# A change to a kernel

A Trainium2 kernel in raw Bass. Each change is traced through the code before it is run; then its result is given, and at the end why.

## The inputs

From the reference program:

~~~python
kernel_name = 'mk_lm_tower_d1_tok_ids4096_r4_ade688'
~~~

The reference program's inputs, by name, type and shape:

~~~text
x: int32 [16, 512]
L0_tok_W: float32 [1024, 4100]
L0_tok_b: float32 [1024]
L0_attn_Win: float32 [128, 1024]
L0_attn_bin: float32 [128]
L0_attn_ln1_w: float32 [4, 128]
L0_attn_ln1_b: float32 [4, 128]
L0_attn_phz_re: float32 [4, 128]
L0_attn_phz_im: float32 [4, 128]
L0_attn_lc_re: float32 [4, 128]
L0_attn_lc_im: float32 [4, 128]
L0_attn_sc_lin: float32 [4, 128]
L0_attn_ln2_w: float32 [4, 128]
L0_attn_ln2_b: float32 [4, 128]
L0_attn_W1: float32 [4, 512, 128]
L0_attn_b1: float32 [4, 512]
L0_attn_W2: float32 [4, 128, 512]
L0_attn_b2: float32 [4, 128]
L0_attn_lnl_w: float32 [128]
L0_attn_lnl_b: float32 [128]
L0_attn_Wout: float32 [1024, 128]
L0_attn_bout: float32 [1024]
L0_ffn_W: float32 [1024, 1024]
L0_ffn_bias: float32 [1024]
L0_ffn_A: float32 [16, 16, 1024]
L0_ffn_Bf: float32 [16, 1024, 16]
L0_ffn_coeffs: float32 [16]
L0_ffn_scales: float32 [16]
~~~

## The kernel

This version passes the check below. Parts that the changes do not touch are left out, as marked.

~~~python
import concourse.bass as bass
from concourse import mybir
from contextlib import ExitStack
P = 128
ABSMAX = bass.bass_isa.ReduceOp.absmax
VOCAB, DIM, DFF, DEPTH = 1024, 128, 512, 4
NSEQ, SEQ = 16, 512
ORDER = 4
EXP = 16 * 16
TILES = NSEQ * SEQ // P
TPS = SEQ // P
STEPS = 2 * TPS
ROUNDS = NSEQ // 2
ROWS = ORDER * (VOCAB + 1)
HALF = ROWS // 2
WIDE = VOCAB + DIM
RING = 2 * STEPS
# ... lines 18 to 29 left out
GATHERS = [
# ... lines 31 to 35 left out
    [[(4, 1)], [(5, 0), (3, 3), (4, 2)]],
    [[(5, 1)], [(6, 0), (4, 3), (5, 2), (6, 1)]],
# ... lines 38 to 71 stand in the diff
    f32, f16, bf16, i32 = mybir.dt.float32, mybir.dt.float16, mybir.dt.bfloat16, mybir.dt.int32
    u32 = mybir.dt.uint32
    ALU, ACT, AX = mybir.AluOpType, mybir.ActivationFunctionType, mybir.AxisListType
    HV = VOCAB // 2
    VC = VOCAB // P
    FC = DFF // P
    KC = EXP // P
    ctx = ExitStack()
    with ctx:
# ... lines 81 to 84 left out
        def sem(name):
            return ctx.enter_context(nc.semaphore(name))
# ... lines 87 to 97 left out
        we = sb("we", [P, VC, 2, VOCAB], f16)
# ... lines 99 to 103 left out
        G = sb("G", [P, RING, WIDE])
# ... lines 105 to 111 left out
        fg = sb("fg", [P, FC, SEQ])
# ... lines 113 to 116 left out
        AR = sb("AR", [P, 3 * VOCAB])
        tokb_row = sb("tokb_row", [P, WIDE])
        h2 = [AR[:, 0:VOCAB], AR[:, VOCAB:2 * VOCAB]]
        ez = AR[:, 2 * VOCAB:3 * VOCAB]
        ezT = [sb("ezT0", [P, 2, VOCAB], f16), sb("ezT1", [P, 2, VOCAB], f16)]
        oh = sb("oh", [P, HV])
# ... lines 123 to 129 left out
        TC = pb("TC", [P, SEQ])
        TF = pb("TF", [P, SEQ])
# ... lines 132 to 151 stand in the diff
        wof = bias_row
        weff = we[:, :, :, :].rearrange("p v h o -> p (v h o)").bitcast(f32).rearrange("p (v o) -> p v o", v=VC)
        wsum = [FO, FW]
        def S(n, w=DEPTH):
# ... lines 156 to 163 left out
        dmax, dmaxp, wpart = S(92, 3), S(96, 3), S(100, 4)
        bmax = S(104, 1)
# ... lines 166 to 174 stand in the diff
        s_mT, s_md, s_mo, s_mx = (sem(n) for n in ("max_turned", "max_diagonal", "max_spread", "max_known"))
        s_cp = [sem("comb_products_out0"), sem("comb_products_out1")]
        s_const = sem("consts")
        s_idx2 = sem("idx_offset")
        s_dv = sem("dve_setup")
        s_lo_chain = sem("vector_setup_chain")
        s_pl = sem("pool_setup")
        s_turns = sem("late_cos_sin")
        s_rad = sem("radius")
        s_pmag = sem("magnitude")
        s_winc, s_winp, s_winT, s_bpp, s_bp = (sem(n) for n in (
            "win_centred", "win_transposed", "win_t_copied", "bp_product", "bp_done"))
        s_ptp, s_pte, s_ptt, s_ptr = (sem(n) for n in (
            "ptab_product", "ptab_evacuated", "ptab_turned", "ptab_rows"))
        s_ptd = [sem("ptab_out0"), sem("ptab_out1")]
        s_ptl = sem("ptab_out_last")
        s_b1m, s_bom, s_lom = sem("b1_product"), sem("bo_product"), sem("lora_product")
        s_lbs, s_lad, s_max = sem("lora_b_weighted"), sem("lora_added"), sem("wmax_part")
        s_hi, s_lo, s_whi, s_wlo = sem("w_hi"), sem("w_lo"), sem("dense_hi"), sem("dense_lo")
        s_fill = sem("g_filled")
# ... lines 195 to 201 stand in the diff
            "stats", "meanvar", "vareps", "rstd", "z", "zT", "x", "rot", "scan", "prod", "y", "yT", "h"))
        f_st, f_mv, f_ve, f_rs, f_z, f_zT, f_zh, f_zl, f_f1, f_g, f_f2, f_y, f_yT, f_h = (sem("ffn_" + n) for n in (
            "stats", "meanvar", "vareps", "rstd", "z", "zT", "zh", "zl", "f1", "g", "f2", "y", "yT", "h"))
        l_nm = sem("last_shift")
        l_st, l_mv, l_ve, l_rs, l_z, l_zT, l_zh, l_zl = (sem("last_" + n) for n in (
            "stats", "meanvar", "vareps", "rstd", "z", "zT", "zh", "zl"))
        e_wo, e_h2, e_st, e_mv, e_ve, e_rs, e_z, e_zh, e_zl, e_T, e_mm, e_out = (sem("end_" + n) for n in (
            "wo", "h2", "stats", "meanvar", "vareps", "rstd", "z", "zh", "zl", "turned", "mm", "out"))
        s_out = [sem("out_dma0"), sem("out_dma1")]
        s_out_b = sem("out_dma_second_half")
        def after(eng, s, v):
            if not (isinstance(v, int) and v <= 0):
                eng.wait_ge(s, v)
        def held(eng, v):
            return v if isinstance(v, int) else eng.to_reg(v)
        class Round:
# ... lines 218 to 225 left out
            def end_mm(self, k):
                return 0 <= STEPS * (self.n - 1) + k - 1 < TILES
            def end_late(self, k):
                return 0 <= STEPS * (self.n - 1) + k - 2 < TILES
            def tiles(self, plan):
                got = [(STEPS * (self.n + 1) + j, q) for j, q in plan]
                return [(t, q) for t, q in got if t < TILES]
            def gathers(self, k, part):
# ... lines 234 to 243 stand in the diff
                plan = (STATS_FIRST if self.n == 0 else STATS)[k]
                return [t for t in (STEPS * (self.n + 1) + j for j in plan) if t < TILES]
# ... lines 246 to 249 left out
            def at(self, table, k, part=None):
                got = table.get(k, ([], [], []) if part is not None else []) if self.first else []
                return got if part is None or not self.first else got[part]
# ... lines 253 to 259 left out
        def _(sp):
            tokv = tok_w.rearrange("(v p) j -> p v j", p=P)
            def block_in(b):
                for half in range(2):
                    if b >= 2:
                        sp.wait_ge(s_ptp, 2 * (b - 2) + half + 1)
                    sp.dma_start(wblk[b % 2][half], tokv[:, 4 * half:4 * half + 4, 512 * b:512 * b + 512]).then_inc(s_wblk[b % 2][half], 16)
            sp.dma_start(idx_sb[:, :, :], idx).then_inc(s_idx, 16)
            sp.dma_start(tokb_row[:, 0:VOCAB], tok_b.partition_broadcast(P)).then_inc(s_tb, 16)
            sp.dma_start(par[:, :], cols).then_inc(s_par, 16)
            sp.dma_start(win_sb, win).then_inc(s_win, 16)
            sp.dma_start(bin_row[:, :], bin_.partition_broadcast(P)).then_inc(s_rows, 16)
            sp.dma_start(w1f, w1t).then_inc(s_w1, 16)
# ... lines 273 to 301 stand in the diff
                    sp.dma_start(comb_lo[rows, 0:VOCAB], tok_wt[rows, :]).then_inc(s_cw[q], 16)
                else:
                    sp.dma_start(comb_hi[rows.start - HALF:rows.stop - HALF, 0:VOCAB], tok_wt[rows, :]).then_inc(s_cw[q], 16)
            for q, n in COPY_ORDER:
# ... lines 306 to 316 stand in the diff
            rounds(sp, body)
            sp.wait_ge(s_out[0], 16 * TILES // 2)
            sp.wait_ge(s_out[1], 16 * TILES // 2)
            sp.wait_ge(s_out_b, 16 * TILES)
            for b in range(2):
                sp.wait_ge(s_ptd[b], 64)
            sp.wait_ge(s_ptl, 16)
            sp.wait_ge(s_cp[0], 16 * 7)
            sp.wait_ge(s_cp[1], 16 * 4)
# ... lines 326 to 328 left out
        def _(pool):
# ... lines 330 to 332 left out
            nc.gpsimd.memset(tokb_row[:, VOCAB:WIDE], 0.0).then_inc(s_one, 1)
# ... lines 334 to 341 left out
            def tokens(t, q):
                if q == 0:
                    pool.wait_ge(s_fill, t + 1)
                after(pool, s_g[t % STEPS], 64 * (t // STEPS) + 16 * q)
                gather(G[:, t % RING, 0:VOCAB], tok_wt, idx_sb[:, t, q:q + 1], s_g[t % STEPS])
            def projected(t, q):
                last = ((q + 1) * (VOCAB + 1) - 1) // 512
                pool.wait_ge(s_ptd[0], 16 * min(last // 2 + 1, 4))
                pool.wait_ge(s_ptd[1], 16 * min((last + 1) // 2, 4))
                if last == 8:
# ... lines 352 to 358 stand in the diff
                    pool.wait_ge(s_fill, t + 1)
                for n in (0, 1) if q < 2 else (2, 3):
                    pool.wait_ge(s_cw[n], 64)
# ... lines 362 to 368 stand in the diff
                else:
                    gather(G[:, t % RING, :], comb_hi, idx_hi[:, t, q - 2:q - 1], s_g[t % STEPS])
# ... lines 371 to 375 left out
            def rstd(n, tiles, mvsem, vesem, rssem, v, at=0):
                q = slice(at, at + tiles)
                pool.wait_ge(mvsem, v + 1)
                nc.gpsimd.tensor_tensor(ve[n][:, q], mv[n][:, q, 1], eps_t[:, 0:tiles], ALU.add).then_inc(vesem, 1)
                pool.wait_ge(vesem, v + 1)
                nc.gpsimd.tensor_tensor(rs[n][:, q], ve[n][:, q], mhalf[:, 0:tiles], ALU.pow).then_inc(rssem, 1)
# ... lines 382 to 390 left out
            def body(r):
                p = r.p
                for k in range(STEPS):
# ... lines 394 to 401 stand in the diff
                                    projected(t, q)
                        for t, q in r.gathers(k, part):
                            if t < 2 * STEPS:
                                continue
                            if t < 3 * STEPS and q < 2:
                                tokens(t, q)
                                if part == T:
# ... lines 409 to 450 left out
        def _(act):
            def fill(slot):
                nc.scalar.activation(G[:, slot, :], tokb_row[:, :], ACT.Copy).then_inc(s_fill, 1)
            act.wait_ge(s_tb, 16)
            act.wait_ge(s_one, 1)
            for t in range(TPS):
                fill(t)
            act.wait_ge(s_winp, 1)
# ... lines 459 to 468 stand in the diff
            def high(dst, src, n):
                nc.scalar.activation(dst, src, ACT.Identity, scale=wsc[:, n:n + 1]).then_inc(s_hi, 1)
            def rows_copied(b):
                act.wait_ge(s_ptt, b + 1)
                if b >= 2:
                    act.wait_ge(s_ptd[b % 2], 16 * (b // 2))
                    act.wait_ge(s_cp[b % 2], 16 * (b // 2 + (2 if b in (6, 8) else 0)))
# ... lines 476 to 496 stand in the diff
                act.wait_ge(s_ptp, 2 * b + 2)
                if b >= 2:
                    act.wait_ge(s_ptt, b - 1)
                nc.scalar.activation(ptT[b % 2][:, 0:n], FO[:, HV * (b % 2):HV * (b % 2) + n], ACT.Identity, bias=bp4).then_inc(s_pte, 1)
                if b >= 1:
                    rows_copied(b - 1)
                if b == 8:
                    rows_copied(8)
            def weights_high():
                act.wait_ge(s_scaled, 1)
# ... lines 507 to 513 stand in the diff
                nc.scalar.activation(we[:, LORA_ORDER[i], 0, :], wsum[i % 2][:, :], ACT.Identity, scale=wsc[:, 0:1]).then_inc(s_whi, 1)
            def body(r):
                p = r.p
                for k in range(STEPS):
                    u, uf, tau, L, Lf = STEPS * p + k, STEPS * p + k - 1, STEPS * (p - 1) + k, k // 2, (k - 1) % STEPS // 2
                    def x_conv():
# ... lines 520 to 525 stand in the diff
                        weights_high()
                        table_block(0)
                        table_block(1)
                    if r.ffn(k):
                        act.wait_ge(f_zT, uf + 1)
                        after(act, f_f1, 4 * uf)
# ... lines 532 to 538 stand in the diff
                        after(act, l_zT, 2 * (p - 1) + k)
# ... lines 540 to 543 left out
                    def last_high():
# ... lines 545 to 547 left out
                        nc.scalar.activation(lzh[k][:, :], TC[:, :], ACT.Copy, scale=ZUP).then_inc(l_zh, 1)
                    if r.last(k) and not r.ffn_first(k):
                        last_high()
                    def refill():
                        if r.end(k) and tau + RING < TILES:
                            act.wait_ge(e_h2, tau + 1)
# ... lines 554 to 559 stand in the diff
                                last_high()
                            act.wait_ge(f_f1, 4 * uf + c + 1)
                            after(act, f_f2, uf)
                            nc.scalar.activation(fg[:, c, :], F1[c % 2][:, :], ACT.Silu, bias=b1p[:, FC * Lf + c:FC * Lf + c + 1],
                                                 scale=wds[:, 1:2]).then_inc(f_g, 1)
                    def end_high():
                        act.wait_ge(e_T, tau + 1)
                        after(act, e_mm, 2 * tau - 2)
                        nc.scalar.activation(ezT[k % 2][:, 0, :], FW[:, :], ACT.Copy, scale=ZUP).then_inc(e_zh, 1)
                    if r.end(k) and not (k == 0 or r.ffn_first(k)):
                        end_high()
                    if r.ffn(k):
# ... lines 572 to 588 stand in the diff
        @block.tensor
        def _(pe):
# ... lines 591 to 597 left out
            turn(FO, win_sb, VC).then_inc(s_winp, 1)
            pe.wait_ge(s_winT, 1)
            pe.wait_ge(s_par, 16)
# ... lines 601 to 603 left out
            def bias_products():
                pe.wait_ge(s_w1, 16)
# ... lines 606 to 610 left out
                pe.wait_ge(s_wo, 16)
# ... lines 612 to 615 left out
            def turn_block(b):
# ... lines 617 to 619 left out
                else:
                    pe.wait_ge(s_ptr, b - 1)
                at = HV * (b % 2)
                if b < 8:
                    turn(FW[:, at:at + HV], ptT[b % 2], 4).then_inc(s_ptt, 1)
# ... lines 625 to 627 left out
            def table_half(i):
# ... lines 629 to 640 left out
                last.then_inc(s_ptp, 1)
# ... lines 642 to 645 left out
            def direct(s):
                pe.wait_ge(s_bp, 1)
# ... lines 648 to 656 stand in the diff
                        turn(F1[half], G[:, tile, HV * half:HV * half + HV], 4).then_inc(s_dT, 1)
                    for half in range(2):
                        n = 2 * tile + half
                        pe.wait_ge(s_dc, n + 1)
                        for v in range(4):
                            last = mm(TC[:, P * t:P * t + P], GT[half][:, P * v:P * v + P], winT[:, 4 * half + v, :],
                                      start=half == 0 and v == 0, stop=half == 1 and v == 3)
                        last.then_inc(s_dp, 1)
            def turn_max(src):
                nc.tensor.transpose(F1[0][0:3, 0:P], src, ident[:, :]).then_inc(s_mT, 1)
            def spread_max(n):
                pe.wait_ge(s_md, n)
                mm(F1[1][:, 0:3], lzn[0:3, 0:P], dg[0:3, 0:3], start=True, stop=True).then_inc(s_mo, 1)
            bias_products()
            direct(0)
            def split3(dst, wh, wl, ah, al, start, stop):
                mm(dst, wh, ah, start=start, stop=False)
                mm(dst, wl, ah, start=False, stop=False)
# ... lines 675 to 681 stand in the diff
                    pe.wait_ge(s_pte, 9)
                    pe.wait_ge(s_ptr, 9)
                else:
                    pe.wait_ge(s_wlo, i - 1)
                for n in range(2):
                    o = slice(n * HV, n * HV + HV)
# ... lines 688 to 691 left out
            def body(r):
                p = r.p
                for k in range(STEPS + 1 if r.n == ROUNDS else STEPS):
                    u, uf, tau, Lf = STEPS * p + k, STEPS * p + k - 1, STEPS * (p - 1) + k, (k - 1) % STEPS // 2
                    def project():
                        s, t = k // TPS, k % TPS
                        pe.wait_ge(l_zl, 2 * (p - 1) + s + 1)
                        if tau == 0:
                            pe.wait_ge(s_wlo, VC)
                        after(pe, e_zh, tau)
                        after(pe, e_zl, tau)
                        for n in range(2):
                            o = slice(n * HV, n * HV + HV)
# ... lines 705 to 707 left out
                        last.then_inc(e_wo, 1)
# ... lines 709 to 714 stand in the diff
                        after(pe, f_h, uf)
                        turn(TF, fz, TPS).then_inc(f_zT, 1)
                    def z_last():
# ... lines 718 to 723 left out
                        else:
                            pe.wait_ge(c_h, u)
                        turn(TC, lzn, TPS).then_inc(l_zT, 1)
                    def end_half(n, v0=0, v1=VC):
                        tp = tau - 1
                        o = slice(n * HV, n * HV + HV)
                        if v0 == 0:
                            if n == 0:
                                if r.n == 1 and k == 1:
                                    pe.wait_ge(s_wlo, VC)
# ... lines 734 to 779 left out
                    if r.first and k == 0:
                        pe.wait_ge(s_max, 2)
# ... lines 782 to 789 left out
                    def set_up(part):
                        for i in r.at(HALVES, k, part):
                            table_half(i)
                        for i in r.at(LORA, k, part):
# ... lines 794 to 799 stand in the diff
                        up(0)
# ... lines 801 to 820 left out
                    if r.layers:
# ... lines 822 to 824 left out
                        turn(TC, cy, TPS).then_inc(c_yT, 1)
                    if dense:
                        end_half(1, 0, 1)
# ... lines 828 to 833 stand in the diff
                        z_end()
                        if dense:
                            end_half(1, 3)
                    elif dense:
                        end_half(1, 1)
                    set_up(2)
# ... lines 840 to 846 stand in the diff
            V = nc.vector
            done = [0]
            def chain(ins):
                done[0] += 1
                ins.then_inc(s_lo_chain, 1)
                dve.wait_ge(s_lo_chain, done[0])
            dve.wait_ge(s_idx, 16)
# ... lines 854 to 857 left out
            dve.wait_ge(s_par, 16)
# ... lines 859 to 861 left out
            dve.wait_ge(s_win, 16)
# ... lines 863 to 886 left out
            def largest_known(n, dst):
                dve.wait_ge(s_mT, n)
                chain(V.tensor_reduce(dg[0:3, 3:4], F1[0][0:3, 0:P], AX.X, ALU.max))
                V.tensor_scalar(dg[0:3, 0:3], ident[0:3, 0:3], dg[0:3, 3:4], None, ALU.mult).then_inc(s_md, 1)
                dve.wait_ge(s_mo, n)
                chain(V.tensor_copy(dst, F1[1][:, 0:3]))
                V.nop().then_inc(s_mx, 1)
# ... lines 894 to 972 left out
            def tile_stats(t):
                dve.wait_ge(s_g[t % STEPS], 64 * (t // STEPS + 1))
                n = t % STEPS
                for q in range(2):
                    last = V.bn_stats(st["i"][:, n, 6 * q:6 * q + 6], G[:, t % RING, q * HV:q * HV + HV])
                last.then_inc(i_st, 1)
                dve.wait_ge(s_const, 2)
                dve.wait_ge(i_st, t + 1)
                V.bn_aggr(mv["i"][:, n, :], st["i"][:, n, :]).then_inc(i_mv, 1)
            for t in range(TPS):
                tile_stats(t)
            def body(r):
                p = r.p
                for k in range(r.steps()):
                    u, uf, tau, L, Lf = STEPS * p + k, STEPS * p + k - 1, STEPS * (p - 1) + k, k // 2, (k - 1) % STEPS // 2
# ... lines 988 to 1025 left out
                    if r.first and k == 1:
# ... lines 1027 to 1031 left out
                        for t in range(TPS, STEPS):
                            tile_stats(t)
                    if layers and k < 2:
                        v = 2 * p + k
                        if r.first:
                            dve.wait_ge(s_dp, STEPS * (k + 1))
# ... lines 1038 to 1047 stand in the diff
                            slot = TPS * k + t
                            at = (STEPS * p + slot) % RING
                            row = TC[:, P * t:P * t + P] if r.first else G[:, at, VOCAB:WIDE]
# ... lines 1051 to 1095 left out
                    def ones():
                        dve.wait_ge(s_lom, VC)
                        V.memset(ez[:, 0:1], 1.0).then_inc(s_dv, 1)
# ... lines 1099 to 1110 left out
                    def lora_sum(i):
                        v, acc = LORA_ORDER[i], wsum[i % 2][:, :]
                        dve.wait_ge(s_weff, 16 * VC // 2)
                        dve.wait_ge(s_lom, i + 1)
                        if v > 0:
                            V.tensor_tensor(acc, weff[:, v, :], acc, ALU.add).then_inc(s_lad, 1)
                        else:
                            chain(V.tensor_tensor(acc, weff[:, 0, :], acc, ALU.add))
                            V.scalar_tensor_tensor(out=acc, in0=bias_row, scalar=ident[:, 0:1], in1=acc,
                                                   op0=ALU.mult, op1=ALU.add).then_inc(s_lad, 1)
                    def lora_low(i):
                        v, acc = LORA_ORDER[i], wsum[i % 2][:, :]
# ... lines 1123 to 1146 stand in the diff
                        chain(V.scalar_tensor_tensor(out=t1[:, 0:1], in0=dmax[:, 0:1], scalar=2.0, in1=t1[:, 0:1], op0=ALU.mult, op1=ALU.add))
                        chain(V.tensor_tensor(wmax[:, 0:1], t1[:, 0:1], bmax, ALU.max))
                        scale(0)
                    def out_half():
                        tp = tau - 1
                        dve.wait_ge(e_mm, 2 * tp + 1)
                        hb = h2[(k - 1) % 2][:, 0:HV]
                        V.scalar_tensor_tensor(out=hb, in0=FO[:, 0:HV], scalar=wds[:, 0:1], in1=hb, op0=ALU.mult, op1=ALU.add).then_inc(e_out, 1)
                    def conv_sum():
# ... lines 1156 to 1162 stand in the diff
                            back()
                        low_halves(False, True)
                        if r.end_mm(k):
                            out_half()
                        for t in r.stats_at(k)[:-1]:
                            tile_stats(t)
# ... lines 1169 to 1179 left out
                    else:
                        if end:
                            end_sum()
                        if r.first and k in (2, 3):
                            doubled(SEQ // 2, cm2, sm2, k, k + 1)
                            V.nop().then_inc(s_turns, 1)
                        if r.first and k == 0:
                            weights_prepared()
                            largest_known(1, wmax)
# ... lines 1189 to 1200 stand in the diff
                        if end:
                            end_z()
                        if r.ffn_first(k):
# ... lines 1204 to 1210 stand in the diff
                        if r.end_mm(k):
                            out_half()
                        if layers:
                            conv_sum()
# ... lines 1215 to 1233 stand in the diff
           L0_attn_b1, L0_attn_W2, L0_attn_b2, L0_attn_lnl_w, L0_attn_lnl_b, L0_attn_Wout, L0_attn_bout, L0_ffn_W,
           L0_ffn_bias, L0_ffn_A, L0_ffn_Bf, L0_ffn_coeffs, L0_ffn_scales):
# ... lines 1236 to 1267 left out
    ptab = nc.dram_tensor("ptab", (ROWS, DIM), mybir.dt.float32, kind="Internal").ap()
    comb_lo = nc.dram_tensor("comb_lo", (HALF, WIDE), mybir.dt.float32, kind="Internal").ap()
    comb_hi = nc.dram_tensor("comb_hi", (HALF, WIDE), mybir.dt.float32, kind="Internal").ap()
# ... lines 1271 to 1273 left out
~~~

## The check

Each version is built for the chip and then run in the instruction-level simulator with its race detector on. The run must end, and the outputs must be finite and agree with the reference within bounds. A version can fail by a data race, a semaphore race, a deadlock, NaN or inf, wrong values, a read of memory that it has not written, or a refusal by the build. The simulator fills memory that was never written with NaN and refuses most reads of bytes that still belong to an earlier tile. The race detector takes semaphore waits and drains, with what follows from them, as order. Queue order serves between TensorE's matmuls and transposes, except in the row-tile case below; on another engine it does not order a compute instruction's write after an earlier compute instruction's read, whatever the distance. It also counts as data races, when nothing orders them, two engines on one PSUM bank and 32-partition quadrant, reads included; two matmuls from different row tiles of one tiling mode into one bank and quadrant; and two Pool instructions in which different Q7 cores both read or both write the same 16 partitions, the cores being counted from each operand's start partition. A wait on an engine's compute instruction covers its earlier compute instructions. Most reads of SBUF or PSUM bytes last written under another tensor's name are refused, padding included.

## Change 1, to the kernel above

~~~diff
--- before.py
+++ after.py
@@ -38,34 +38,24 @@
     [[(5, 3)], [(7, 0), (6, 2), (7, 1), (6, 3)]],
 ]
 EARLY_TOKENS = [
-    [[], [(0, 0), (1, 0)]],
-    [[(2, 0)], [(3, 0), (0, 1), (1, 1), (2, 1), (3, 1), (0, 2), (1, 2)]],
-    [[(2, 2)], [(3, 2), (0, 3), (1, 3), (2, 3), (3, 3)]],
-    [[(4, 0)], [(5, 0), (6, 0), (7, 0)]],
-    [[(4, 1)], [(5, 1), (6, 1), (7, 1)]],
-    [[(4, 2)], [(5, 2), (6, 2), (7, 2)]],
-    [[(4, 3)], [(5, 3), (6, 3), (7, 3)]],
-    [[], []],
-]
-EARLY_PROJECTED = [
     [[], []],
     [[], []],
-    [[], [(0, 0), (1, 0), (2, 0), (3, 0)]],
-    [[], [(0, 1), (1, 1), (2, 1), (3, 1)]],
-    [[], [(0, 2), (1, 2), (2, 2), (3, 2)]],
-    [[], [(0, 3), (1, 3), (2, 3), (3, 3)]],
-    [[], [(4, 0), (5, 0), (6, 0), (7, 0)]],
-    [[(4, 1)], [(5, 1), (6, 1), (7, 1), (4, 2), (5, 2), (6, 2), (7, 2)]],
+    [[(0, 0)], [(1, 0), (2, 0), (3, 0), (0, 1)]],
+    [[(1, 1)], [(2, 1), (3, 1), (0, 2), (1, 2)]],
+    [[(2, 2)], [(3, 2), (0, 3), (1, 3), (2, 3), (3, 3)]],
+    [[(4, 0)], [(5, 0), (6, 0), (7, 0), (4, 1), (5, 1)]],
+    [[(6, 1)], [(7, 1), (4, 2), (5, 2), (6, 2), (4, 3), (5, 3)]],
+    [[(7, 2)], [(6, 3), (7, 3)]],
 ]
-LATE_PROJECTED = [[(-4, 3)], [(-3, 3), (-2, 3), (-1, 3)]]
 STATS = [[-2, -1], [], [], [0], [1], [2], [3], [4, 5]]
-STATS_FIRST = [[], [], [], [0, 1], [2, 3], [], [], [4, 5]]
-HALVES = {0: ([0, 1], [], [2, 3]), 1: ([4, 5], [], [6, 7]), 2: ([8], [9], [10, 11]), 3: ([12], [13], [14, 15, 16, 17])}
-BLOCKS = {2: [4, 5], 3: [6, 7, 8]}
+STATS_FIRST = [[], [], [], [], [], [0, 1], [2, 3], [4, 5]]
+HALVES = {0: ([], [], [0, 1, 2, 3]), 1: ([4, 5], [], [6, 7]), 2: ([8], [], [9, 10, 11]), 3: ([12], [], [13, 14, 15]), 4: ([16], [], [17])}
+BLOCKS = {1: [2, 3], 2: [4, 5], 3: [6, 7], 4: [8]}
+DIRECT = {(0, 5): [8, 9], (0, 6): [10, 11], (1, 0): [12, 13, 14, 15]}
 COPY_ORDER = [(q, n) for q in (2, 3, 0, 1) for n in range(4)]
-LORA = {5: ([], [0], [1]), 6: ([], [2], [3]), 7: ([4, 5], [6], [7])}
-LORA_EARLY = {6: [0, 1], 7: [4, 5]}
-LORA_LATE = {6: [2, 3], 7: [6, 7]}
+LORA = {5: ([], [], [0, 1]), 6: ([], [2], [3, 4]), 7: ([], [5], [6, 7])}
+LORA_EARLY = {(0, 6): [0, 1], (0, 7): [3, 4], (1, 0): [6, 7]}
+LORA_MID = {6: [2], 7: [5]}
 LORA_ORDER = [1, 2, 3, 4, 5, 6, 7, 0]
 def program(nc, idx, tok_wt, tok_w, cols, tok_b, win, bin_, w1t, w2t, woutt, bout, ffn_wt, ffn_bias,
             lora_a, lora_bt, out, ptab, comb_lo, comb_hi):
@@ -132,20 +122,22 @@
         F1 = [pb("F1a", [P, SEQ]), pb("F1b", [P, SEQ])]
         FO = pb("FO", [P, VOCAB])
         FW = pb("FW", [P, VOCAB])
-        wblk = [[we[:, 4 * b + 2 * n:4 * b + 2 * n + 2, :, :].rearrange("p a b c -> p (a b c)").bitcast(f32).rearrange("p (v j) -> p v j", v=4)
-                 for n in range(2)] for b in range(2)]
+        spare = G[:, RING - TPS:RING, :].rearrange("p t c -> p (t c)")
+        wblk = [[we[:, 4 + 2 * n:6 + 2 * n, :, :].rearrange("p a b c -> p (a b c)").bitcast(f32).rearrange("p (v j) -> p v j", v=4)
+                 for n in range(2)],
+                [spare[:, 4 * HV * n:4 * HV * n + 4 * HV].rearrange("p (v j) -> p v j", v=4) for n in range(2)]]
         wtail = sb("wtail", [P, VC, ORDER])
         dg = sb("dg", [P, 4])
-        GT = [AR[:, HV * n:HV * n + HV] for n in range(2)]
+        GT = [fg[:, n, :] for n in range(2)]
         ptT = [AR[:, VOCAB + HV * n:VOCAB + HV * n + HV] for n in range(2)]
-        pt_rows = [AR[:, 2 * VOCAB + HV * n:2 * VOCAB + HV * n + HV].rearrange("p (t d) -> p t d", t=4) for n in range(2)]
+        pt_rows = [AR[:, HV * n:HV * n + HV].rearrange("p (t d) -> p t d", t=4) for n in range(2)]
         win_sb = conv[:, 4:6, :].rearrange("p a b -> p (a b)")
         winT = ezT[0][:, :, :].rearrange("p a b -> p (a b)").bitcast(f32).rearrange("p (v d) -> p v d", v=VC)
         w1f = w2[:, :, :, :].rearrange("p a b c -> p (a b c)")
         la = AR[:, 0:2 * VOCAB].rearrange("p (k i) -> p k i", k=KC)
         lb = [AR[:, 2 * VOCAB:3 * VOCAB], ezT[1][:, :, :].rearrange("p a b -> p (a b)").bitcast(f32)]
         tmp = [fg[:, 2 * n:2 * n + 2, :].rearrange("p a b -> p (a b)") for n in range(2)]
-        tmp_late = [lb[1][:, HV * n:HV * n + HV] for n in range(2)]
+        tmp_late = [lb[0][:, HV * n:HV * n + HV] for n in range(2)]
         nsel, mix = oh[:, 0:P], oh[:, P:2 * P]
         bout_row = ezT[1][:, :, :].rearrange("p a b -> p (a b)").bitcast(f32)
         bias_row = lz[:, :, :].rearrange("p a b -> p (a b)").bitcast(f32)
@@ -166,9 +158,9 @@
         cm2, sm2 = S(108), S(112)
         def pcol(name, n=0, w=1):
             return par[:, PCOLS[name][0] + n:PCOLS[name][0] + n + w]
-        s_par, s_idx, s_rows, s_win, s_w1, s_wo, s_w2, s_weff, s_lora, s_bo = (
+        s_par, s_idx, s_rows, s_win, s_w1, s_wo, s_w2, s_weff, s_lora, s_lb, s_bo = (
             sem(n) for n in ("par_in", "idx_in", "rows_in", "win_in", "w1_in", "wo_in", "w2_in",
-                             "ffnw_in", "lora_in", "bout_in"))
+                             "ffnw_in", "lora_in", "lora_b_in", "bout_in"))
         s_wblk = [[sem("wblk_in%d%d" % (b, n)) for n in range(2)] for b in range(2)]
         s_tb, s_bf, s_wt = sem("tok_b_in"), sem("ffn_bias_in"), sem("wblk_tail_in")
         s_cw = [sem("comb_rows_copied%d" % q) for q in range(ORDER)]
@@ -195,7 +187,7 @@
         s_scaled = sem("w_scale")
         s_g = [sem("gathered_sum%d" % n) for n in range(STEPS)]
         s_gp = [sem("gathered_projected%d" % n) for n in range(STEPS)]
-        s_dT, s_dc, s_dp = sem("direct_turned"), sem("direct_copied"), sem("direct_product")
+        s_dT, s_dc, s_dp, s_dg = sem("direct_turned"), sem("direct_copied"), sem("direct_product"), sem("direct_in_ring")
         s_one = sem("constant_rows")
         i_st, i_mv, i_ve, i_rs, i_h = (sem("in_" + n) for n in ("stats", "meanvar", "vareps", "rstd", "h"))
         c_st, c_mv, c_ve, c_rs, c_z, c_zT, c_x, c_rot, c_scan, c_prod, c_y, c_yT, c_h = (sem("conv_" + n) for n in (
@@ -234,10 +226,10 @@
                 return [] if self.n == 0 else self.tiles(GATHERS[k][part])
             def early_tokens(self, k, part):
                 return self.tiles(EARLY_TOKENS[k][part]) if self.n == 0 else []
-            def early_projected(self, k, part):
-                if self.n == 0:
-                    return self.tiles(EARLY_PROJECTED[k][part])
-                return self.tiles(LATE_PROJECTED[part]) if self.n == 1 and k == 0 else []
+            def direct(self, k):
+                return DIRECT.get((self.n, k), [])
+            def lora_early(self, k):
+                return LORA_EARLY.get((self.n, k), [])
             def stats_at(self, k):
                 if k >= STEPS:
                     return []
@@ -273,29 +265,54 @@
             sp.dma_start(wof, woutt).then_inc(s_wo, 16)
             sp.dma_start(bout_row, bout.partition_broadcast(P)).then_inc(s_bo, 16)
             sp.dma_start(wtail[:, :, :], tokv[:, :, 8 * 512:ROWS]).then_inc(s_wt, 16)
+            def rows_out(b):
+                sp.wait_ge(s_ptr, b + 1)
+                w = ROWS - 8 * 512
+                if b == 8:
+                    sp.dma_start(ptab[8 * 512:ROWS, :], pt_rows[0][0:w, 0, :]).then_inc(s_ptl, 16)
+                    sp.dma_start(comb_hi[8 * 512 - HALF:HALF, VOCAB:WIDE], pt_rows[0][0:w, 0, :]).then_inc(s_cp[0], 16)
+                else:
+                    sp.dma_start(ptab[512 * b:512 * b + 512, :].rearrange("(t p) d -> p t d", p=P), pt_rows[b % 2]).then_inc(s_ptd[b % 2], 16)
+                    if b < 4:
+                        sp.dma_start(comb_lo[512 * b:512 * b + 512, VOCAB:WIDE].rearrange("(t p) d -> p t d", p=P), pt_rows[b % 2]).then_inc(s_cp[b % 2], 16)
+                    elif b == 4:
+                        sp.dma_start(comb_lo[4 * 512:HALF, VOCAB:WIDE], pt_rows[0][0:2, 0, :]).then_inc(s_cp[0], 16)
+                        sp.dma_start(comb_hi[0:P - 2, VOCAB:WIDE], pt_rows[0][2:P, 0, :]).then_inc(s_cp[0], 16)
+                        sp.dma_start(comb_hi[P - 2:4 * P - 2, VOCAB:WIDE].rearrange("(t p) d -> p t d", p=P), pt_rows[0][:, 1:4, :]).then_inc(s_cp[0], 16)
+                    else:
+                        sp.dma_start(comb_hi[512 * b - HALF:512 * b + 512 - HALF, VOCAB:WIDE].rearrange("(t p) d -> p t d", p=P), pt_rows[b % 2]).then_inc(s_cp[b % 2], 16)
             sp.wait_ge(s_g[STEPS - 1], 16)
             block_in(0)
             block_in(1)
             sp.wait_ge(s_lo, 1)
             sp.dma_start(w2[:, :, :, :], w2t).then_inc(s_w2, 16)
+            sp.wait_ge(s_lo, 2)
             for b in range(2, 8):
                 block_in(b)
-            sp.wait_ge(s_lo, 2)
-            sp.dma_start(bias_row, ffn_bias.partition_broadcast(P)).then_inc(s_bf, 16)
-            sp.wait_ge(s_dp, STEPS * 2)
+                if b >= 3:
+                    rows_out(b - 3)
+                if b == 3:
+                    sp.dma_start(bias_row, ffn_bias.partition_broadcast(P)).then_inc(s_bf, 16)
+                    sp.dma_start(lb[1], lora_bt[:, 1, :]).then_inc(s_lb, 16)
+                if b == 4:
+                    for v in range(0, VC // 2, 2):
+                        sp.dma_start(weff[:, v:v + 2, :], ffn_wt[:, v:v + 2, :]).then_inc(s_weff, 16)
+            sp.wait_ge(s_turns, 2)
+            sp.dma_start(lb[0], lora_bt[:, 0, :]).then_inc(s_lb, 16)
+            rows_out(5)
+            rows_out(6)
+            sp.wait_ge(s_ptp, 16)
+            for v in range(VC // 2, VC, 2):
+                sp.dma_start(weff[:, v:v + 2, :], ffn_wt[:, v:v + 2, :]).then_inc(s_weff, 16)
+            rows_out(7)
+            rows_out(8)
             sp.wait_ge(s_ptt, 9)
-            sp.dma_start(la, lora_a).then_inc(s_lora, 16)
             for b in range(2):
                 sp.wait_ge(s_ptd[b], 64)
             sp.wait_ge(s_ptl, 16)
             sp.wait_ge(s_cp[0], 16 * 7)
             sp.wait_ge(s_cp[1], 16 * 4)
-            sp.wait_ge(s_turns, 2)
-            for q in range(KC):
-                sp.dma_start(lb[q], lora_bt[:, q, :]).then_inc(s_lora, 16)
-            sp.wait_ge(s_ptp, 16)
-            for v in range(0, VC, 2):
-                sp.dma_start(weff[:, v:v + 2, :], ffn_wt[:, v:v + 2, :]).then_inc(s_weff, 16)
+            sp.dma_start(la, lora_a).then_inc(s_lora, 16)
             def copy_rows(q, n):
                 rows = slice((VOCAB + 1) * q + 256 * n, (VOCAB + 1) * q + (256 * n + 256 if n < 3 else VOCAB + 1))
                 if q < 2:
@@ -306,11 +323,11 @@
                 copy_rows(q, n)
             def body(r):
                 for k in range(r.steps()):
-                    if r.end_late(k):
+                    if r.end_late(k) and r.n >= 2:
                         tau = STEPS * (r.p - 1) + k - 2
                         sp.wait_ge(e_out, 2 * tau + 2)
                         sp.dma_start(out[bass.ds(tau * P, P), HV:VOCAB], oh[:, :]).then_inc(s_out_b, 16)
-                    if r.end_mm(k):
+                    if r.end_mm(k) and (r.n >= 2 or k == STEPS - 1):
                         tau = STEPS * (r.p - 1) + k - 1
                         sp.wait_ge(e_out, 2 * tau + 1)
                         sp.dma_start(out[bass.ds(tau * P, P), 0:HV], h2[(k - 1) % 2][:, 0:HV]).then_inc(s_out[(k - 1) % 2], 16)
@@ -352,7 +369,7 @@
                     pool.wait_ge(s_ptl, 16)
                 if q == 0:
                     pool.wait_ge(s_fill, t + 1)
-                after(pool, s_gp[t % STEPS], 64 * (t // STEPS - 1) + 16 * q)
+                after(pool, s_gp[t % STEPS], 16 * q)
                 gather(G[:, t % RING, VOCAB:WIDE], ptab[0:(q + 1) * (VOCAB + 1), :], idx_sb[:, t, q:q + 1], s_gp[t % STEPS])
             def whole(t, q):
                 if q == 0:
@@ -362,7 +379,7 @@
                 pool.wait_ge(s_cp[0], 16 * 7)
                 pool.wait_ge(s_cp[1], 16 * 4)
                 if t < 3 * STEPS:
-                    pool.wait_ge(s_gp[t % STEPS], 64 + 32)
+                    pool.wait_ge(s_gp[t % STEPS], 32)
                 after(pool, s_g[t % STEPS], 64 * (t // STEPS) + 16 * q)
                 if q < 2:
                     gather(G[:, t % RING, :], comb_lo, idx_sb[:, t, q:q + 1], s_g[t % STEPS])
@@ -394,8 +411,6 @@
                     def gathers(part):
                         for t, q in r.early_tokens(k, part):
                             tokens(t, q)
-                        for t, q in r.early_projected(k, part):
-                            projected(t, q)
                         if part == T and r.n == 1:
                             for t, q in r.gathers(k, E):
                                 if q < 2 and t >= 2 * STEPS:
@@ -459,10 +474,11 @@
             nc.scalar.activation(winT.rearrange("p v d -> p (v d)"), FO[:, :], ACT.Copy).then_inc(s_winT, 1)
             act.wait_ge(s_pmag, 1)
             nc.scalar.activation(rad, mag, ACT.Tanh).then_inc(s_rad, 1)
-            for t in range(TPS, RING):
+            for t in range(TPS, RING - TPS):
                 fill(t)
-            def direct_copied(s):
-                for n in range(STEPS * s, STEPS * s + STEPS):
+            act.wait_ge(s_bp, 1)
+            def direct_copied(first, last):
+                for n in range(2 * first, 2 * last + 2):
                     act.wait_ge(s_dT, n + 1)
                     after(act, s_dp, n - 1)
                     nc.scalar.activation(GT[n % 2], F1[n % 2][:, :], ACT.Copy).then_inc(s_dc, 1)
@@ -476,21 +492,8 @@
                 w = ROWS - 8 * 512
                 if b < 8:
                     nc.scalar.activation(pt_rows[b % 2].rearrange("p t d -> p (t d)"), FW[:, HV * (b % 2):HV * (b % 2) + HV], ACT.Copy).then_inc(s_ptr, 1)
-                    act.wait_ge(s_ptr, b + 1)
-                    nc.scalar.dma_start(ptab[512 * b:512 * b + 512, :].rearrange("(t p) d -> p t d", p=P), pt_rows[b % 2]).then_inc(s_ptd[b % 2], 16)
-                    if b < 4:
-                        nc.scalar.dma_start(comb_lo[512 * b:512 * b + 512, VOCAB:WIDE].rearrange("(t p) d -> p t d", p=P), pt_rows[b % 2]).then_inc(s_cp[b % 2], 16)
-                    elif b == 4:
-                        nc.scalar.dma_start(comb_lo[4 * 512:HALF, VOCAB:WIDE], pt_rows[0][0:2, 0, :]).then_inc(s_cp[0], 16)
-                        nc.scalar.dma_start(comb_hi[0:P - 2, VOCAB:WIDE], pt_rows[0][2:P, 0, :]).then_inc(s_cp[0], 16)
-                        nc.scalar.dma_start(comb_hi[P - 2:4 * P - 2, VOCAB:WIDE].rearrange("(t p) d -> p t d", p=P), pt_rows[0][:, 1:4, :]).then_inc(s_cp[0], 16)
-                    else:
-                        nc.scalar.dma_start(comb_hi[512 * b - HALF:512 * b + 512 - HALF, VOCAB:WIDE].rearrange("(t p) d -> p t d", p=P), pt_rows[b % 2]).then_inc(s_cp[b % 2], 16)
                 else:
                     nc.scalar.activation(pt_rows[0][0:w, 0, :], FW[0:w, 0:P], ACT.Copy).then_inc(s_ptr, 1)
-                    act.wait_ge(s_ptr, 9)
-                    nc.scalar.dma_start(ptab[8 * 512:ROWS, :], pt_rows[0][0:w, 0, :]).then_inc(s_ptl, 16)
-                    nc.scalar.dma_start(comb_hi[8 * 512 - HALF:HALF, VOCAB:WIDE], pt_rows[0][0:w, 0, :]).then_inc(s_cp[0], 16)
             def table_block(b):
                 n = 512 if b < 8 else ROWS - 8 * 512
                 act.wait_ge(s_bp, 1)
@@ -507,7 +510,7 @@
                 high(w1h[:, :], w1f, 1)
                 act.wait_ge(s_scaled, 2)
                 high(woh[:, :], wof, 2)
-            direct_copied(0)
+            direct_copied(0, TPS - 1)
             def dense_high(i):
                 act.wait_ge(s_lad, i + 1)
                 act.wait_ge(s_scaled, 3)
@@ -520,6 +523,9 @@
                         act.wait_ge(c_zT, u + 1)
                         after(act, c_yT, u)
                         nc.scalar.activation(cx, TC[:, :], ACT.Silu, bias=pcol("ln1_b", L), scale=pcol("ln1_w", L)).then_inc(c_x, 1)
+                    if r.n == 1 and k >= 2:
+                        act.wait_ge(e_out, 2 * (tau - 2) + 1)
+                        nc.scalar.dma_start(out[bass.ds((tau - 2) * P, P), 0:HV], h2[k % 2][:, 0:HV]).then_inc(s_out[k % 2], 16)
                     if r.layers and not r.ffn_first(k) and not (r.first and k == 1):
                         x_conv()
                     if r.first and k == 0:
@@ -532,7 +538,7 @@
                         nc.scalar.activation(fzh[:, :], TF[:, :], ACT.Copy, scale=ZUP).then_inc(f_zh, 1)
                     if r.ffn_first(k):
                         x_conv()
-                    for i in r.at(LORA_EARLY, k):
+                    for i in r.lora_early(k):
                         dense_high(i)
                     if r.last(k):
                         act.wait_ge(l_nm, 2 * (p - 1) + k + 1)
@@ -554,6 +560,9 @@
                             fill(k + STEPS * ((p + 1) % 2))
                     if k >= 2:
                         refill()
+                    if r.n == 1 and k >= 2:
+                        act.wait_ge(e_out, 2 * (tau - 2) + 2)
+                        nc.scalar.dma_start(out[bass.ds((tau - 2) * P, P), HV:VOCAB], oh[:, :]).then_inc(s_out_b, 16)
                     if r.ffn(k):
                         for c in range(FC):
                             if r.ffn_first(k) and c == 2:
@@ -572,17 +581,24 @@
                         act.wait_ge(f_f2, uf + 1)
                         after(act, f_yT, uf)
                         nc.scalar.activation(fy[:, :], TF[:, :], ACT.Identity, bias=pcol("b2", Lf)).then_inc(f_y, 1)
+                    tiles = r.direct(k)
+                    if tiles:
+                        direct_copied(tiles[0], tiles[-1])
+                        act.wait_ge(s_dp, 2 * tiles[-1] + 2)
+                        nc.scalar.activation(G[:, tiles[0]:tiles[-1] + 1, VOCAB:WIDE], TC[:, 0:P * len(tiles)].rearrange("p (t d) -> p t d", d=P), ACT.Copy).then_inc(s_dg, 1)
                     if r.end(k) and (k == 0 or r.ffn_first(k)):
                         end_high()
+                    if r.first and k == 1:
+                        direct_copied(TPS, STEPS - 1)
+                        x_conv()
+                    for i in r.at(LORA_MID, k):
+                        dense_high(i)
                     for b in r.at(BLOCKS, k):
                         table_block(b)
-                    if r.first and k == 1:
-                        direct_copied(1)
-                        x_conv()
-                        table_block(2)
-                        table_block(3)
-                    for i in r.at(LORA_LATE, k):
-                        dense_high(i)
+                    if r.first and k == 4:
+                        act.wait_ge(s_ptp, 16)
+                        for t in range(RING - TPS, RING):
+                            fill(t)
                     if k < 2:
                         refill()
             rounds(act, body)
@@ -648,9 +664,10 @@
                 if s == 1:
                     pe.wait_ge(f_g, FC)
                     pe.wait_ge(c_h, 1)
-                for t in range(TPS):
-                    tile = TPS * s + t
-                    pe.wait_ge(s_g[tile], 64)
+                direct_tiles(range(TPS * s, TPS * s + TPS))
+            def direct_tiles(tiles):
+                for t, tile in enumerate(tiles):
+                    pe.wait_ge(s_g[tile % STEPS], 64 * (tile // STEPS + 1))
                     for half in range(2):
                         n = 2 * tile + half
                         after(pe, s_dc, n - 1)
@@ -675,7 +692,8 @@
                 return mm(dst, wh, al, start=False, stop=stop)
             def lora(i):
                 v, dst = LORA_ORDER[i], wsum[i % 2]
-                pe.wait_ge(s_lora, 16 * (1 + KC))
+                pe.wait_ge(s_lora, 16)
+                pe.wait_ge(s_lb, 16 * KC)
                 pe.wait_ge(s_lbs, 1)
                 pe.wait_ge(s_weff, 16 * VC // 2)
                 if i < 2:
@@ -709,6 +727,7 @@
                     def z_conv():
                         pe.wait_ge(c_z, u + 1)
                         after(pe, c_h, u)
+                        after(pe, s_dg, len([n for n in DIRECT if n < (r.n, k)]))
                         turn(TC, cz, TPS).then_inc(c_zT, 1)
                     def z_ffn():
                         pe.wait_ge(f_z, uf + 1)
@@ -794,6 +813,7 @@
                             lora(i)
                     set_up(0)
                     if r.first and k == 6:
+                        spread_max(2)
                         pe.wait_ge(s_mx, 2)
                     if r.ffn(k) and not (r.first and k == 1):
                         pe.wait_ge(f_zl, uf + 1)
@@ -828,6 +848,9 @@
                     if r.ffn(k) and not (r.first and k == 1):
                         pe.wait_ge(f_y, uf + 1)
                         turn(TF, fy, TPS).then_inc(f_yT, 1)
+                    if r.direct(k):
+                        pe.wait_ge(c_h, u + 1)
+                        direct_tiles(r.direct(k))
                     if r.ffn(k) and r.end(k) and k == 0:
                         if dense:
                             end_half(1, 1, 3)
@@ -840,7 +863,6 @@
                     if r.first and k == 5:
                         pe.wait_ge(s_max, 3)
                         turn_max(dmaxp)
-                        spread_max(2)
             rounds(pe, body)
         @block.vector
         def _(dve):
@@ -1038,10 +1060,10 @@
                         else:
                             for t in range(TPS * v, TPS * v + TPS):
                                 dve.wait_ge(s_g[t % STEPS], 64 * (t // STEPS + 1))
-                                if r.n == 1:
-                                    dve.wait_ge(s_gp[t % STEPS], 64)
-                                elif r.n == 2:
-                                    dve.wait_ge(s_gp[t % STEPS], 64 + 32)
+                                if r.n == 2:
+                                    dve.wait_ge(s_gp[t % STEPS], 32)
+                            if r.n == 1:
+                                dve.wait_ge(s_dg, 2 + k)
                         dve.wait_ge(i_rs, TPS * v + TPS)
                         after(dve, f_h, u - 1)
                         for t in range(TPS):
@@ -1123,24 +1145,24 @@
                         dve.wait_ge(s_whi, i + 1)
                         V.scalar_tensor_tensor(out=we[:, v, 1, :], in0=acc, scalar=wsc[:, 0:1], in1=we[:, v, 0, :],
                                                op0=ALU.mult, op1=ALU.subtract).then_inc(s_wlo, 1)
-                    def largest_lora():
-                        dve.wait_ge(s_lora, 16 * (1 + KC))
+                    def largest_lora_b():
+                        dve.wait_ge(s_lb, 16 * KC)
                         dve.wait_ge(s_bf, 16)
                         chain(V.tensor_reduce(bmax, bias_row, AX.X, ALU.max, apply_absolute_value=True))
                         for q in range(KC):
                             chain(V.tensor_scalar(lb[q], lb[q], lw[:, q:q + 1], None, ALU.mult))
+                            chain(V.tensor_reduce(wpart[:, q:q + 1], lb[q], AX.X, ALU.max, apply_absolute_value=True))
+                        chain(V.tensor_tensor(dmaxp[:, 2:3], wpart[:, 0:1], wpart[:, 1:2], ALU.max))
+                    def largest_lora_a():
+                        dve.wait_ge(s_lora, 16)
+                        for q in range(KC):
                             chain(V.tensor_scalar(la[:, q, 1:VOCAB], la[:, q, 1:VOCAB], la[:, q, 0:1], None, ALU.subtract))
                             chain(V.memset(la[:, q, 0:1], 0.0))
                         V.nop().then_inc(s_lbs, 1)
                         chain(V.tensor_reduce(dmaxp[:, 1:2], la, AX.XY, ALU.max, apply_absolute_value=True))
-                        for q in range(KC):
-                            chain(V.tensor_reduce(wpart[:, q:q + 1], lb[q], AX.X, ALU.max, apply_absolute_value=True))
-                        chain(V.tensor_tensor(dmaxp[:, 2:3], wpart[:, 0:1], wpart[:, 1:2], ALU.max))
-                    def largest_dense():
-                        dve.wait_ge(s_weff, 16 * VC // 2)
-                        for q in range(VC // 2):
-                            chain(V.tensor_reduce(wpart[:, q:q + 1], weff[:, 2 * q:2 * q + 2, :], AX.XY, ALU.max, apply_absolute_value=True))
-                        V.tensor_reduce(dmaxp[:, 0:1], wpart, AX.X, ALU.max, apply_absolute_value=True).then_inc(s_max, 1)
+                    def largest_dense(q):
+                        dve.wait_ge(s_weff, 16 * (q + 1))
+                        chain(V.tensor_reduce(wpart[:, q:q + 1], weff[:, 2 * q:2 * q + 2, :], AX.XY, ALU.max, apply_absolute_value=True))
                     def dense_scale():
                         chain(V.tensor_tensor(t1[:, 0:1], dmax[:, 1:2], dmax[:, 2:3], ALU.mult))
                         chain(V.tensor_scalar(t1[:, 0:1], t1[:, 0:1], float(EXP), None, ALU.mult))
@@ -1156,7 +1178,13 @@
                         dve.wait_ge(c_yT, u + 1)
                         V.tensor_tensor(flat(hc), flat(hc), TC[:, :], ALU.add).then_inc(c_h, 1)
                     if end and k == 0:
+                        for i in r.lora_early(k):
+                            lora_sum(i)
                         low_halves(True, False)
+                        for i in r.lora_early(k):
+                            lora_low(i)
+                        if r.n == 1:
+                            ones()
                         if layers:
                             scans()
                         if layers:
@@ -1189,12 +1217,13 @@
                             scale(1)
                             scale(2)
                         if r.first and k == 6:
+                            largest_known(2, dmax)
                             dense_scale()
-                        for i in r.at(LORA_EARLY, k):
+                        for i in r.lora_early(k):
                             lora_sum(i)
                         if not r.ffn_first(k):
                             low_halves(not (r.first and k == 1), True)
-                        for i in r.at(LORA_EARLY, k):
+                        for i in r.lora_early(k):
                             lora_low(i)
                         if layers:
                             scans()
@@ -1204,7 +1233,7 @@
                             low_halves(False, True)
                         if layers:
                             back()
-                        for t in r.stats_at(k):
+                        for t in r.stats_at(k) if not r.first else []:
                             tile_stats(t)
                         if end:
                             end_low()
@@ -1215,19 +1244,22 @@
                         if r.first and k == 0:
                             stats_ffn(u, hc)
                             weights_low()
+                        if r.first:
+                            for t in r.stats_at(k):
+                                tile_stats(t)
+                            if k == 4:
+                                largest_lora_b()
+                            if k == 5:
+                                largest_lora_a()
+                                for q in range(VC // 2):
+                                    largest_dense(q)
+                                V.tensor_reduce(dmaxp[:, 0:1], wpart, AX.X, ALU.max, apply_absolute_value=True).then_inc(s_max, 1)
+                            for i in r.at(LORA_MID, k):
+                                lora_sum(i)
+                            for i in r.at(LORA_MID, k):
+                                lora_low(i)
                         if ffn and not (r.first and k == 1):
                             ffn_sum()
-                        if r.first and k == 4:
-                            largest_lora()
-                        if r.first and k == 5:
-                            largest_dense()
-                            largest_known(2, dmax)
-                        for i in r.at(LORA_LATE, k):
-                            lora_sum(i)
-                        for i in r.at(LORA_LATE, k):
-                            lora_low(i)
-                        if r.first and k == STEPS - 1:
-                            ones()
             rounds(dve, body)
 def kernel(x, L0_tok_W, L0_tok_b, L0_attn_Win, L0_attn_bin, L0_attn_ln1_w, L0_attn_ln1_b, L0_attn_phz_re,
            L0_attn_phz_im, L0_attn_lc_re, L0_attn_lc_im, L0_attn_sc_lin, L0_attn_ln2_w, L0_attn_ln2_b, L0_attn_W1,
~~~

### Trace

1. Hunks, in order.
- Tables: EARLY_TOKENS is later. The projected tables are replaced by DIRECT (tiles 8 to 15). HALVES, BLOCKS, STATS_FIRST and the LORA tables are re-timed.
- Buffers: wblk[0] is we[4:8] and wblk[1] is G slots 12 to 15. GT moves to fg, pt_rows to AR[0:1024] and tmp_late to lb[0].
- Semaphores: s_lb and s_dg are new.
- SP: rows_out takes over the ptab/comb DMAs. The loads of bias, lb, weff and la are reordered, and the round-1 output DMAs are thinned.
- Pool: the s_gp counts drop by 64.
- ACT: slots 12 to 15 are filled late. Round-1 outputs, direct copies and the s_dg increment are added.
- PE: direct_tiles is added, s_lora is split, and spread_max(2) moves to k=6.
- DVE: s_dg waits are added, largest_lora is split, largest_dense becomes per-chunk, and lora sums move.

2. Is the new wblk[1] large enough and free? spare holds 4*1152 = 4608 floats and two halves need 4096. Initial fills now stop at slot 11. The late fills follow `act.wait_ge(s_ptp, 16)`, which covers halves 0 to 15 and hence block 7, the last user. s_fill then counts 4, 12, 16. Tile 12 is first gathered at k=5 behind `pool.wait_ge(s_fill, t + 1)` = 13, which ACT reaches at k=4. The ring is sound.

3. Do the table counts agree? HALVES gives 0-3, 4-7, 8-11, 12-15, 16-17 at k=0..4. BLOCKS gives 2-3, 4-5, 6-7, 8 at k=1..4, after blocks 0 and 1 at k=0. table_block(8) waits s_ptp 18, and half 17 is issued in PE part 2 of k=4. No cycle appears there.

4. SP stream: block_in(b) for b=2..7 waits s_ptp 2, 4, ..., 12 at its second half, interleaved with rows_out(0..4), which need s_ptr 1..5. ACT's rows_copied(b) for b=2 needs s_ptd[0] 16 and s_cp[0] 16, from rows_out(0) at SP b=3. Block 3's load precedes rows_out(0) and needs s_ptp 4, from halves 0 to 3. For b=6, ACT waits s_ptd[0] 48 and s_cp[0] 80: blocks 0, 2 and 4 give three ptab DMAs and 1+1+3 comb DMAs. rows_out(4) comes at SP b=7, whose load needs s_ptp 12, half 11 at k=2. That is before block 6 is copied. These waits each take the full count issued so far.

5. lb[0] is loaded after `sp.wait_ge(s_turns, 2)`, raised by DVE at k=2 and 3, and tmp_late is lb[0], used by that same work. The DVE reader at k=4 waits `s_lb, 16 * KC` = 32, the full count of two DMAs. la waits for s_ptt 9 and every ptab/comb DMA, so the AR row buffers are free. s_lora is now a single DMA and its wait is 16.

6. weff: SP issues chunks v=0 and v=2 back to back at b==4, then v=4 and v=6 back to back after s_ptp 16. All four use `.then_inc(s_weff, 16)` and no s_weff wait stands between them. PE and lora_sum wait for 64, the full total. The new reader is `dve.wait_ge(s_weff, 16 * (q + 1))`, followed by a read of weff[:, 2q:2q+2, :]. What does 16 prove at q=0? The Trainium skill (DMA: Bandwidth & Descriptors) says that DMAs on one queue do not complete in order. It adds that when two DMAs in flight share a semaphore, later engine completions may fill the count awaited for the earlier one. Taken alone, the wait meant for chunk 0 can be met in part by chunk 2's increments.

7. Could some earlier wait already have made the chunks complete before DVE gets there? At k=5 DVE runs largest_lora_a first, with `dve.wait_ge(s_lora, 16)`. SP issues la after issuing all weff chunks, but it waits only on s_ptr, s_ptt, s_ptd, s_ptl and s_cp in between. None of these is incremented by a weff DMA. PE's s_weff waits in lora(i) start at k=5 part 2 behind s_lbs, and DVE waits on nothing from PE after them before largest_dense. So none of SP's waits, between the four DMAs or before la's issue, is on the four DMAs' own semaphore. The old code waited for 64 and then read. At q=0, 1 and 2 the threshold is a partial count. Only q=3 asks for the full 64.

8. Remaining places. spread_max(2) at PE k=6 waits s_md 2, which DVE raises in largest_known(2) at k=6 after s_mT 2 from PE's k=5. dense_scale follows it and s_mx reaches 2. No cycle.

9. Round-1 outputs: ACT sends tiles 0 to 5 at k=2..7. SP sends first half of tile 6 at k=7 and then tile 7 in round 2; second halves 6 and 7 go at round 2, k=0 and 1. Each tile goes once, so the final totals hold. The parity matches: tile k-2 uses h2[k%2]. The DVE waits before rewriting h2 and oh are in left-out lines.

10. Direct tiles: n runs 16..31, and s_dc, s_dT and s_dp continue from 16, since steps 0 and 1 covered n 0..15. TC is written after c_h u+1, and z_conv waits s_dg with the number of earlier DIRECT keys: 1 at (0,6), 2 at (0,7) and (1,0), 3 at (1,1). DVE waits 2 at (1,0) and 3 at (1,1). GT in fg is written on ACT after f_f2 of the same step, so its F2 readers are done. z_last also turns into TC at (1,1). Its order against ACT's s_dg copy depends on left-out placement, so that remains open.

11. LORA timing: products 0 and 1 at k=5, summed at (0,6). Product 2 is at k=6 in MID. 3 and 4 go at (0,7), 5 in MID at 7, and 6 and 7 at (1,0). ACT's dense_high order is 0,1,2,3,4,5,6,7, as s_whi needs.

12. Weighing: steps 2 to 5 and 8 to 11 show no certain fault; the z_last question is only possible. Step 6 likely stands on every schedule, as the wait asks for a partial count whatever the timing. It is met at round 0, k=5. Expected first failure: a semaphore race on s_weff at the wait for 16. The uncertainty is whether the detector treats partial counts of same-queue DMAs as ambiguous.

Verdict before the run: it fails with a semaphore race (chance of passing: 21 in 100).

### Result

The version passed the check. It also gave the right result on a Trainium2 chip.

## Why change 1 passed

A near version failed with a data race:

~~~text
RaceCondition: Single-core race (core 0)
READ(ezT0) without proper synchronization with prior op WRITE(ezT0) which is DVE instruction #603, but this READ is only synchronized with DVE instructions through #593.
Prior Instruction I-15057 : DVE TensorScalarPtr wait:S[end_zh]>=1 out=[dt.float16@ezT0_set+1024:[[2048, 128], [1, 1024]]] in=[dt.float32@FW_set:[[1024, 128], [1, 1024]], 256, dt.float16@ezT0_set:[[2048, 128], [1, 1024]]] op0=AluOpType.mult reverse0=False op1=AluOpType.subtract reverse1=False apply_transpose=False is_tensor_scalar_addr=False is_scalar_tensor_tensor=True is_tensor_tensor_scan=False negate_second_output=False  update:S[end_zl]++1
[cut]
~~~

From that version to this one:

~~~diff
--- before.py
+++ after.py
@@ -582,4 +582,9 @@
                         after(act, f_yT, uf)
                         nc.scalar.activation(fy[:, :], TF[:, :], ACT.Identity, bias=pcol("b2", Lf)).then_inc(f_y, 1)
+                    tiles = r.direct(k)
+                    if tiles:
+                        direct_copied(tiles[0], tiles[-1])
+                        act.wait_ge(s_dp, 2 * tiles[-1] + 2)
+                        nc.scalar.activation(G[:, tiles[0]:tiles[-1] + 1, VOCAB:WIDE], TC[:, 0:P * len(tiles)].rearrange("p (t d) -> p t d", d=P), ACT.Copy).then_inc(s_dg, 1)
                     if r.end(k) and (k == 0 or r.ffn_first(k)):
                         end_high()
@@ -589,9 +594,4 @@
                     for i in r.at(LORA_MID, k):
                         dense_high(i)
-                    tiles = r.direct(k)
-                    if tiles:
-                        direct_copied(tiles[0], tiles[-1])
-                        act.wait_ge(s_dp, 2 * tiles[-1] + 2)
-                        nc.scalar.activation(G[:, tiles[0]:tiles[-1] + 1, VOCAB:WIDE], TC[:, 0:P * len(tiles)].rearrange("p (t d) -> p t d", d=P), ACT.Copy).then_inc(s_dg, 1)
                     for b in r.at(BLOCKS, k):
                         table_block(b)
@@ -849,4 +849,7 @@
                         pe.wait_ge(f_y, uf + 1)
                         turn(TF, fy, TPS).then_inc(f_yT, 1)
+                    if r.direct(k):
+                        pe.wait_ge(c_h, u + 1)
+                        direct_tiles(r.direct(k))
                     if r.ffn(k) and r.end(k) and k == 0:
                         if dense:
@@ -857,7 +860,4 @@
                     elif dense:
                         end_half(1, 1)
-                    if r.direct(k):
-                        pe.wait_ge(c_h, u + 1)
-                        direct_tiles(r.direct(k))
                     set_up(2)
                     if r.first and k == 5:
~~~

The riskiest place is the direct product at `(1, 0): [12, 13, 14, 15]`. It reads `winT`, a float32 view of `ezT[0]`, in the step where output tile 0 refills `ezT[0]`.

This version keeps the old bytes alive on two sides. PE issues `direct_tiles(r.direct(k))` before `z_end()`. ACT runs `direct_copied`, then `act.wait_ge(s_dp, 2 * tiles[-1] + 2)`, which is 32, and only then `end_high()`. `end_high()` writes the high half and raises `e_zh`. The DVE low-half write waits for that, as the message shows: `wait:S[end_zh]>=1`. Both halves therefore follow the last `winT` read.

The near version had the direct work after `end_high()` on ACT, and after `z_end()` on PE. The message names DVE #603, which writes float16 at `ezT0_set+1024` and raises `end_zl`, as the write that a READ(ezT0) is not ordered after. The reader is cut off; it is likely the PE matmul on `winT`, since those are the lines that moved. Such a read is not merely unordered: it could take output data for weights.

The rule is that an aliased buffer's last read must be ordered before its reuse. It comes from the code's alias and the message.

The trace in hindsight. Step 10 checked counts, `TC` and `GT` for tiles 12 to 15, but never the operand `winT[:, 4 * half + v, :]`. The line `winT = ezT[0][:, :, :]...bitcast(f32)` and `end_high` at `tau` 0 writing `ezT[k % 2][:, 0, :]` were printed, and would have shown the real risk and its closing wait.

Steps 6, 7 and 12 made the `s_weff` wait for 16 a fault "on every schedule". The count reasoning matches the DMA page: with two loads in flight, engines that finish both can supply increments before the first load has landed. The error was in step 7: SP issues la after all weff chunks on the same queue, and DVE runs `dve.wait_ge(s_lora, 16)` before it comes to the s_weff waits. The run did not flag the waits; likely la's full count covers the earlier weff chunks, since by the DMA page each engine's increment lands after that engine's earlier writes, which no message states. The passing version still has these waits.

Step 2 checked only `wblk[1]`, not the move of `wblk[0]`.

To carry over. When a setup product is moved into a later round, check every operand's alias, weights included, against that round's first writes, and find the wait that puts the last read before them.
